# A change to a kernel

A Trainium2 kernel in raw Bass. Each change is traced through the code before it is run; then its result is given, and at the end why.

## The inputs

From the reference program:

~~~python
kernel_name = 'mk_gps_d1_gnn_r32_6d92fe'
~~~

The reference program's inputs, by name, type and shape:

~~~text
x: float32 [625, 1024]
src: int32 [10000]
dst: int32 [10000]
L0_gnn_W: float32 [4, 1024, 256]
L0_gnn_a_l: float32 [4, 256]
L0_gnn_a_r: float32 [4, 256]
L0_mix_w_qkv: float32 [1024, 3072]
L0_mix_w_o: float32 [1024, 1024]
L0_ffn_weight: float32 [1024, 1024]
L0_ffn_bias: float32 [1024]
~~~

## The kernel

This version passes the check below. Parts that the changes do not touch are left out, as marked.

~~~python
import concourse.bass as bass
from concourse import mybir
from contextlib import ExitStack
def gps_layer(nc, x, edges, a_lr, weights, ffn_weights, bias, out):
    f32, f32r, bf16 = mybir.dt.float32, mybir.dt.float32r, mybir.dt.bfloat16
    f16, i16, i32, fp8 = mybir.dt.float16, mybir.dt.int16, mybir.dt.int32, mybir.dt.float8e4
    ALU, ACT = mybir.AluOpType, mybir.ActivationFunctionType
    AX = mybir.AxisListType
    ds = bass.ds
    N, D = x.shape
    P = 125
    NT = N // P
    KT = D // 128
    HEADS, F = 4, 256
    CH = 512
    DK, PAIR = 64, 128
    NPAIR = D // PAIR
    HP = NPAIR // 2
    E = edges.shape[1]
    ET = E // P
    SEG = ET // NT
    RING = SEG // 2
    STATS = 8
    QUAD = 4
    HALF = (N + 1) // 2 + 1
    NPAD = 2 * ((N + 1) // 2)
    BASE = 4096
    GROUP_SEGS = [(0, 1), (2, 3), (4,)]
    NG = len(GROUP_SEGS)
    assert max(len(g) for g in GROUP_SEGS) * SEG * P < BASE and NT * P == N and ET * P == E
    MAGIC = 12582912.0
    NEG = -1.0e38
    NEG_FLOOR = -4.0e37
    SLOPE, LN_EPS, DEN_EPS = 0.2, 1e-5, 1e-6
    Z_CH, KV_CH = 2, 4
    N1 = N // 2 // 2 * 2
    HALVES = [(slice(0, N1), slice(0, N1)), (slice(N1 - N % 2, N), slice(N1, N))]
    ELS = 4
    RQ = (Z_CH + KV_CH) * KT
    UPS = 2 * NT
    NU = D // CH * KT
    ctx = ExitStack()
    with ctx:
        base = (nc.sbuf_base + 31) // 32 * 32
        AREA = 60480
        RAW, WHI, WLO = 126016, 134208, 142400
        KVO, CNT, MSK, ELB, GAT = 150592, 154752, 161024, 167296, 172320
        PHI, TERN, TMP, FRAW, IOTA, END = 174752, 184992, 193184, 203424, 207520, 208800
        ctx.enter_context(nc.sbuf_tensor("arena", [128, END], mybir.dt.uint8))
        def at(name, shape, dtype, offset):
            return nc.alloc_sbuf_tensor_at(name, shape, dtype, offset=base + offset)
        def sb(name, shape, dtype=f32):
            return ctx.enter_context(nc.sbuf_tensor(name, shape, dtype))
        x_sb = at("x_sb", [P, NT, D], f32, 0)
        act_hi = at("act_hi", [128, KT, N], f32r, 20480)
        act_lo = at("act_lo", [128, KT, N], f32r, 40480)
        z_hi = at("z_hi", [P, NT, D], f32r, AREA)
        z_lo = at("z_lo", [P, NT, D], f32r, AREA + 20480)
        k_sb = at("k_sb", [P, NT, CH], f32, AREA + 40960)
        v_sb = at("v_sb", [P, NT, HP, PAIR + 1], f32, AREA + 51200)
        onehot_dst = at("onehot_dst", [P, RING, NPAD], bf16, AREA)
        onehot_src = at("onehot_src", [P, RING, HALF], bf16, AREA + 20032)
        csum = at("csum", [P, NT, HALF], f32, AREA + 32768)
        row_t_sb = at("row_t_sb", [128, 2, 4, P], f32, AREA + 40960)
        alr = at("alr", [P, 2, D], f32, AREA + 48512)
        edge_i = at("edge_i", [P, 2, ET], i32, AREA + 56704)
        half_i = at("half_i", [P, 2, ET], i32, AREA + 57344)
        dst_f = at("dst_f", [P, ET], f32, AREA + 57984)
        src_half = at("src_half", [P, ET], f32, AREA + 58304)
        src_worth = at("src_worth", [P, ET], f32, AREA + 58624)
        wo_hi = at("wo_hi", [128, KT, D], f32r, AREA)
        wo_lo = at("wo_lo", [128, KT, D], f32r, AREA + 32768)
        w_raw = at("w_raw", [128, QUAD, CH], f32, RAW)
        w_hi = at("w_hi", [128, QUAD, CH], f32r, WHI)
        w_lo = at("w_lo", [128, QUAD, CH], f32r, WLO)
        tern = at("tern", [128, KT, D], fp8, TERN)
        kv_blocks = at("kv_blocks", [128, NPAIR, PAIR + 2], f32, KVO)
        counts = at("counts", [P, NT, NPAD], i16, CNT)
        no_edge = at("no_edge", [P, NT, NPAD], bf16, MSK)
        el_rows = at("el_rows", [P, 2, N], f32, ELB)
        q_t = at("q_t", [128, NPAIR, N], f32, CNT)
        packed = at("packed", [P, NG, NT, HALF], f32, GAT)
        score = at("score", [P, 2, N], f32, GAT)
        exp_a = at("exp_a", [P, N], f32, GAT + 5024)
        exp_b = at("exp_b", [P, N], f32, GAT + 7552)
        prob = at("prob", [P, 2, N], f32, GAT + 10080)
        pt_hi = at("pt_hi", [P, NT, P], f32r, GAT + 15104)
        pt_lo = at("pt_lo", [P, NT, P], f32r, GAT + 17632)
        diag = at("diag", [P, 2, NT, P], f32, FRAW)
        quant_rows = at("quant_rows", [P, 2, D], bf16, AREA)
        junk = at("junk", [P, ELS, F], f32, GAT)
        centred = at("centred", [P, NT, D], f32, RAW)
        f_raw = at("f_raw", [128, 2, CH], f32, FRAW)
        above = at("above", [128, 2, CH], fp8, IOTA)
        bias_sb = at("bias_sb", [P, D], f32, PHI)
        quant_t = at("quant_t", [128, 2, KT, 128], bf16, PHI + 4096)
        tmp = at("tmp", [P, NT, CH], f32, TMP)
        unpack = at("unpack", [P, NT, HALF], f32, TMP)
        rows = at("rows", [P, 2, D], f32, TMP)
        iota = at("iota", [P, NPAD], f16, IOTA)
        ident = sb("ident", [128, 128])
        ident_bf = sb("ident_bf", [128, 128], bf16)
        ones = sb("ones", [128, 128])
        zeros = sb("zeros", [P, CH], f16)
        bn = sb("bn", [P, 4, 6])
        mv = sb("mv", [P, 2])
        ln = sb("ln", [P, NT, 9])
        elr = sb("elr", [P, NT, 2 * HEADS])
        sm = sb("sm", [P, UPS, 6])
        ssum = sb("ssum", [P, UPS])
        rsum = sb("rsum", [P, UPS])
        den = sb("den", [P, 2, 2 * NPAIR])
        amax = sb("amax", [P, NT])
        extremes = sb("extremes", [P, NT, 6])
        abs_sum = sb("abs_sum", [128, NU + 1])
        scales = sb("scales", [128, 8])
        ps = ctx.enter_context(nc.psum_tensor("ps", [128, 8, 512], f32))
        pt_ps = ps[:, 5:8, :].rearrange("p b (c q) -> p (b c) q", q=128)
        AGG = 7
        def sem(name):
            return ctx.enter_context(nc.semaphore(name))
        edges_in, alr_in, bias_in = sem("edges_in"), sem("alr_in"), sem("bias_in")
        row_t_in = sem("row_t_in")
        x_in = [sem(f"x_in{t}") for t in range(NT)]
        raw_in = [sem(f"raw_in{s}") for s in range(QUAD)]
        f_in = [sem(f"f_in{s}") for s in range(2)]
        consts = sem("consts")
        zeros_in = sem("zeros_in")
        kv_zero = sem("kv_zero")
        idx = sem("idx")
        oh_ready, oh_used = sem("oh_ready"), sem("oh_used")
        count_done = sem("count_done")
        bank_free = sem("bank_free")
        ln_a, ln_std = sem("ln_a"), sem("ln_std")
        row_mid, row_ready, row_t = sem("row_mid"), sem("row_ready"), sem("row_t")
        act_ready = sem("act_ready")
        up = sem("up")
        w_hi_ready, w_ready = sem("w_hi_ready"), sem("w_ready")
        w_used = sem("w_used")
        proj_done = sem("proj_done")
        z_hi_ready, z_used = sem("z_hi_ready"), sem("z_used")
        el = sem("el")
        diag_ready = sem("diag_ready")
        el_ps, el_free = sem("el_ps"), sem("el_free")
        st = sem("st")
        exps = sem("exps")
        pr = sem("pr")
        pt_done, pt_hi_ready, pt_ready = sem("pt_done"), sem("pt_hi_ready"), sem("pt_ready")
        agg_done, agg_free = sem("agg_done"), sem("agg_free")
        rs = sem("rs")
        k_min, k_exp, k_ready = sem("k_min"), sem("k_exp"), sem("k_ready")
        q_done, q_min, q_exp, q_ready = sem("q_done"), sem("q_min"), sem("q_exp"), sem("q_ready")
        ones_v, kv_done, kv_free = sem("ones_v"), sem("kv_done"), sem("kv_free")
        f_abs, fscale, fs_ps = sem("f_abs"), sem("fscale"), sem("fs_ps")
        f_above, f_tern = sem("f_above"), sem("f_tern")
        num_done, at_den, at_rec, attn_ready = sem("num_done"), sem("at_den"), sem("at_rec"), sem("attn_ready")
        attn_t, attn_hi, attn_lo = sem("attn_t"), sem("attn_hi"), sem("attn_lo")
        wo_done, x1, centred_in = sem("wo_done"), sem("x1"), sem("centred_in")
        ln_b, ln_p = sem("ln_b"), sem("ln_p")
        gm, gm_ps = sem("gm"), sem("gm_ps")
        held, quant, rounded = sem("held"), sem("quant"), sem("rounded")
        quant_ps, quant_ready = sem("quant_ps"), sem("quant_ready")
        biased, ffn_done, y_ready, stored = sem("biased"), sem("ffn_done"), sem("y_ready"), sem("stored")
        LNS, LNB = 9, 10
        PARTS = [(0, CH), (CH, D)]
        LAST_PARTS = [(0, CH), (CH, CH + CH // 2), (CH + CH // 2, D)]
        NUNIT = HEADS * NT
        UNIT_STEPS = [5, 6, 7, 9, 10, 11, 12, 13, 14, 15]
        PHI_UNIT = UNIT_STEPS.index(KT + 1)
        EL_STEP = 1
        def unit(u):
            return u // NT, u % NT
        def stream_q(i):
            return RQ + i if i < QUAD else RQ + QUAD + 2 * (i - QUAD) + 1
        def stream_o(i):
            return RQ + QUAD + 2 * i if i < NU - QUAD else RQ + NU + i
        NSTREAM = RQ + 2 * NU
        EARLY = RQ + QUAD
        PB = [3, 3, 2]
        def parts_of(t):
            return LAST_PARTS if t == NT - 1 else PARTS
        def part_bank(t, i):
            return 2 * (t % 2) + i
        def quant_bank(b):
            return ps[:, 6 + b, :256].bitcast(bf16)
        block = ctx.enter_context(nc.Block())
        @block.sync
        def _(sp):
            CUTS = [(0, P // 16 * 16), (P // 16 * 16, P)]
            for lo, hi in CUTS:
                sp.dma_start(edge_i[lo:hi, :, :], edges.rearrange("a (p t) -> p a t", p=P)[lo:hi, :, :])\
                  .then_inc(edges_in, 16)
            for t in range(NT):
                for lo, hi in CUTS:
                    sp.dma_start(x_sb[lo:hi, t, :], x[t * P + lo:t * P + hi, :]).then_inc(x_in[t], 16)
            for s in range(QUAD):
                sp.dma_start(w_raw[:, s, :], weights[s]).then_inc(raw_in[s], 16)
            def load_quad(q):
                for s in range(QUAD):
                    sp.wait_ge(w_ready, q * QUAD + (s + 1 - QUAD))
                    sp.dma_start(w_raw[:, s, :], weights[ds(q * QUAD + s, 1)].rearrange("a p n -> p (a n)"))\
                      .then_inc(raw_in[s], 16)
            for s in range(2):
                sp.dma_start(f_raw[:, s, :], ffn_weights[s]).then_inc(f_in[s], 16)
            for lo, hi in CUTS:
                sp.dma_start(alr[lo:hi, :, :], bass.AP(a_lr.tensor, 0, [[0, hi - lo], [D, 2], [1, D]])).then_inc(alr_in, 16)
            with sp.Fori(1, NU // 2) as h:
                for s in range(2):
                    sp.wait_ge(f_abs, h * 2 + (s - 1))
                    sp.dma_start(f_raw[:, s, :], ffn_weights[ds(h * 2 + s, 1)].rearrange("a p n -> p (a n)"))\
                      .then_inc(f_in[s], 16)
            QA = EARLY // QUAD + 1
            assert QA % 2 == 0 and NSTREAM % (2 * QUAD) == 0
            with sp.Fori(1, QA) as q:
                load_quad(q)
            for s in range(2):
                sp.wait_ge(el_ps, 2 * 2)
                sp.dma_start(f_raw[:, s, :], ffn_weights[s]).then_inc(f_in[s], 16)
            with sp.Fori(QA // 2, NSTREAM // QUAD // 2) as h:
                for s in range(2):
                    load_quad(h * 2 + s)
                    u = h * 2 + (s + 2 - QA)
                    sp.wait_ge(f_tern, u - 1)
                    sp.dma_start(f_raw[:, s, :], ffn_weights[ds(u, 1)].rearrange("a p n -> p (a n)"))\
                      .then_inc(f_in[s], 16)
            for u in range(2 + NSTREAM // QUAD - QA, NU):
                sp.wait_ge(f_tern, u - 1)
                sp.dma_start(f_raw[:, u % 2, :], ffn_weights[u]).then_inc(f_in[u % 2], 16)
            sp.wait_ge(q_done, 1)
            for lo, hi in CUTS:
                sp.dma_start(bias_sb[lo:hi, :], bass.AP(bias.tensor, 0, [[0, hi - lo], [1, D]])).then_inc(bias_in, 16)
            for t in range(NT):
                for i, (lo, hi) in enumerate(parts_of(t)):
                    sp.wait_ge(y_ready, 2 * t + i + 1)
                    for r0, r1 in CUTS:
                        sp.dma_start(out[t * P + r0:t * P + r1, lo:hi], x_sb[r0:r1, t, lo:hi]).then_inc(stored, 16)
            sp.wait_ge(stored, 2 * 16 * (2 * NT + 1))
        @block.gpsimd
        def _(pool):
            pool.memset(zeros[:], 0.0).then_inc(zeros_in, 1)
            pool.iota(iota[:], [[1, NPAD]], base=0, channel_multiplier=0,
                      allow_small_or_imprecise_dtypes=True).then_inc(consts, 1)
            pool.memset(ones[:], 1.0).then_inc(consts, 1)
            pool.memset(ident[:], 0.0).then_inc(consts, 1)
            pool.wait_ge(consts, 3)
            pool.affine_select(out=ident[:], in_=ident[:], compare_op=ALU.not_equal, fill=1.0, base=0,
                               pattern=[[-1, 128]], channel_multiplier=1).then_inc(consts, 1)
            pool.memset(kv_blocks[:], 0.0).then_inc(kv_zero, 1)
            def lo_quad(q):
                for s in range(QUAD):
                    pool.wait_ge(w_hi_ready, q * QUAD + (s + 1))
                    pool.tensor_tensor(w_lo[:, s, :], w_raw[:, s, :], w_hi[:, s, :].bitcast(f32),
                                       ALU.subtract).then_inc(w_ready, 1)
            lo_quad(0)
            for t in range(NT):
                for b in range(2):
                    pool.wait_ge(row_t_in, 2 * t + b + 1)
                    sl = (slice(None), slice(4 * b, 4 * b + 4), slice(t * P, (t + 1) * P))
                    pool.tensor_tensor(act_lo[sl], row_t_sb[:, b, :, :], act_hi[sl].bitcast(f32),
                                       ALU.subtract).then_inc(act_ready, 1)
            with pool.Fori(1, EARLY // QUAD) as q:
                lo_quad(q)
            def lo_q(i):
                pool.wait_ge(w_hi_ready, stream_q(i) + 1)
                pool.tensor_tensor(w_lo[:, i % QUAD, :], w_raw[:, stream_q(i) % QUAD, :],
                                   w_hi[:, i % QUAD, :].bitcast(f32), ALU.subtract).then_inc(w_ready, 1)
            def lo_o(i):
                c, k = i // KT, i % KT
                pool.wait_ge(w_hi_ready, stream_o(i) + 1)
                pool.tensor_tensor(wo_lo[:, k, c * CH:(c + 1) * CH], w_raw[:, stream_o(i) % QUAD, :],
                                   wo_hi[:, k, c * CH:(c + 1) * CH].bitcast(f32),
                                   ALU.subtract).then_inc(w_ready, 1)
            for i in range(NU):
                lo_o(i)
                if i + QUAD < NU:
                    lo_q(i + QUAD)
            pool.wait_ge(bias_in, 2 * 16)
            for t in range(NT):
                pool.wait_ge(centred_in, t + 1)
                pool.tensor_tensor(x_sb[:, t, :], x_sb[:, t, :], bias_sb[:], ALU.add).then_inc(biased, 1)
        @block.scalar
        def _(act):
            def hi_unit(slot):
                act.activation(w_hi[:, slot, :], w_raw[:, slot, :], ACT.Copy).then_inc(w_hi_ready, 1)
            def row(t):
                act.wait_ge(ln_a, LNS * t + 5)
                act.activation(ln[:, t, 1:2], ln[:, t, 0:1], ACT.Sqrt).then_inc(ln_std, 1)
                if t >= 2:
                    act.wait_ge(row_t, 2 * (t - 1))
                act.activation(rows[:, t % 2, :], x_sb[:, t, :], ACT.Identity, bias=ln[:, t, 7:8]).then_inc(row_mid, 1)
                act.wait_ge(row_mid, t + 1)
                act.wait_ge(ln_a, LNS * (t + 1))
                act.activation(rows[:, t % 2, :], rows[:, t % 2, :], ACT.Identity, scale=ln[:, t, 6:7])\
                   .then_inc(row_ready, 1)
            def split_rows(t):
                for b in range(2):
                    src = pt_ps[:, 4 * b:4 * b + 4, :P]
                    act.wait_ge(row_t, 2 * t + b + 1)
                    act.activation(act_hi[:, 4 * b:4 * b + 4, t * P:(t + 1) * P], src, ACT.Copy)
                    if t >= 1:
                        act.wait_ge(act_ready, 2 * (t - 1) + b + 1)
                    act.activation(row_t_sb[:, b, :, :], src, ACT.Copy).then_inc(row_t_in, 1)
            def copy_counts(g):
                for nt in range(NT):
                    act.wait_ge(count_done, g * NT + nt + 1)
                    act.activation(packed[:, g, nt, :], ps[:P, nt, :HALF], ACT.Copy).then_inc(bank_free, 1)
            def abs_of(pair):
                for u in (2 * pair, 2 * pair + 1):
                    act.wait_ge(f_in[u % 2], 16 * (u // 2 + 1))
                    act.activation(f_raw[:, u % 2, :], f_raw[:, u % 2, :], ACT.Abs,
                                   accum_out=abs_sum[:, u:u + 1]).then_inc(f_abs, 1)
            row(0)
            for s in range(QUAD):
                act.wait_ge(raw_in[s], 16)
                hi_unit(s)
            row(1)
            abs_of(0)
            for t in range(NT):
                split_rows(t)
                if t + 2 < NT:
                    abs_of(t * 2 + 1)
                    row(t + 2)
                    abs_of(t * 2 + 2)
                elif t + 2 == NT:
                    abs_of(NU // 2 - 1)
                if t in (0, 2):
                    copy_counts(t // 2)
            copy_counts(2)
            def step_split(ci, k, q):
                s = k % QUAD
                act.wait_ge(raw_in[s], q * 16 + 16)
                if k < KT - 1:
                    act.wait_ge(w_used, ci * (KT - 1) + (k + 1))
                else:
                    act.wait_ge(proj_done, ci * NT + NT)
                hi_unit(s)
            with act.Fori(0, Z_CH) as c:
                for k in range(KT - 1):
                    step_split(c, k, c * 2 + (k // QUAD + 1))
                for nt in range(NT):
                    act.wait_ge(proj_done, c * NT + (nt + 1))
                    act.wait_ge(z_used, c * NT + (nt + 1))
                    act.activation(tmp[:, nt, :], ps[:P, nt, :], ACT.Copy).then_inc(bank_free, 1)
                step_split(c, KT - 1, c * 2 + 2)
                for nt in range(NT):
                    act.wait_ge(bank_free, (c + NG) * NT + (nt + 1))
                    act.activation(z_hi[:, nt, ds(c * CH, CH)], tmp[:, nt, :], ACT.Copy).then_inc(z_hi_ready, 1)
            def copy_k(j):
                for nt in range(NT):
                    act.wait_ge(proj_done, (j * 2 + Z_CH) * NT + (nt + 1))
                    act.wait_ge(k_ready, j * NT + (nt + 1))
                    act.activation(tmp[:, nt, :], ps[:P, nt, :], ACT.Copy).then_inc(bank_free, 1)
            def exp_k(j):
                for nt in range(NT):
                    act.wait_ge(k_min, j * NT + (nt + 1))
                    act.activation(k_sb[:, nt, :], k_sb[:, nt, :], ACT.Exp).then_inc(k_exp, 1)
            def exps_of(u, un):
                b = u % 2
                act.wait_ge(st, un * 6 + 6)
                act.wait_ge(pr, un * 2 + 1)
                act.activation(exp_a[:], score[:, b, :], ACT.Exp, bias=sm[:, u, 2:3]).then_inc(exps, 1)
                act.activation(exp_b[:], score[:, b, :], ACT.Exp, bias=sm[:, u, 3:4], scale=SLOPE).then_inc(exps, 1)
            with act.Fori(0, 2) as j:
                for g in range(2 * KT):
# ... lines 365 to 379 left out
                    elif g == 2 * KT - 1:
                        for nt in range(NT):
# ... lines 382 to 384 left out
                            act.activation(v_sb[:, nt, :, 0:PAIR],
                                           ps[:P, nt, :].rearrange("p (r f) -> p r f", f=PAIR),
                                           ACT.Copy).then_inc(bank_free, 1)
                    ci = j * 2 + (Z_CH + g // KT)
                    step_split(ci, g % KT, ci * 2 + (g % KT // QUAD + 1))
                    if g == KT - 1:
                        exp_k(j)
            def hi_at(dst, pos):
                act.wait_ge(raw_in[pos % QUAD], 16 * (pos // QUAD + 1))
                act.activation(dst, w_raw[:, pos % QUAD, :], ACT.Copy).then_inc(w_hi_ready, 1)
            def hi_q(i):
                if i + QUAD < NU:
                    if i % 2 == 0:
                        act.wait_ge(w_used, (Z_CH + KV_CH) * (KT - 1) + i // 2 + 1)
                    else:
                        act.wait_ge(q_done, i + 1)
                    hi_at(w_hi[:, i % QUAD, :], stream_q(i + QUAD))
            def exp_q(r):
                for h, (_, kept) in enumerate(HALVES):
                    act.wait_ge(q_min, 2 * r + h + 1)
                    act.activation(q_t[:, r, kept], q_t[:, r, kept], ACT.Exp).then_inc(q_exp, 1)
            def attn_hi_part(t, b):
                act.wait_ge(attn_t, 2 * t + b + 1)
                act.activation(act_hi[:, 4 * b:4 * b + 4, t * P:(t + 1) * P],
                               ps[:, 4 + b, :].rearrange("p (c q) -> p c q", q=128)[:, :, :P],
                               ACT.Copy).then_inc(attn_hi, 1)
            act.wait_ge(agg_done, NUNIT + 1)
# ... lines 412 to 419 left out
            def second_ln(t):
                act.wait_ge(ln_b, LNB * t + 2)
                act.activation(ln[:, t, 1:2], ln[:, t, 0:1], ACT.Sqrt).then_inc(ln_std, 1)
                act.wait_ge(ln_b, LNB * t + 5)
                act.activation(centred[:, t, :], x_sb[:, t, :], ACT.Identity, bias=ln[:, t, 7:8]).then_inc(centred_in, 1)
# ... lines 425 to 431 left out
            def round_rows(t, h):
                act.wait_ge(quant, 2 * t + h + 1)
                if t >= 2 and h == 0:
                    act.wait_ge(quant_ps, 2 * (t - 1))
                act.activation(quant_rows[:, t % 2, h * CH:(h + 1) * CH], rows[:, t % 2, h * CH:(h + 1) * CH],
                               ACT.Copy, bias=-MAGIC).then_inc(rounded, 1)
            def copy_quant_t(t, b):
                act.wait_ge(quant_ps, 2 * t + b + 1)
                if t >= 2:
                    act.wait_ge(ffn_done, 2 * (t - 1))
                act.activation(quant_t[:, t % 2, 4 * b:4 * b + 4, :P],
                               quant_bank(b).rearrange("p (c q) -> p c q", q=128)[:, :, :P],
                               ACT.Copy).then_inc(quant_ready, 1)
# ... lines 445 to 455 left out
        def _(dve):
            def rstd_step(i, c, signal, n, stride=1):
                if i > 0:
                    dve.wait_ge(signal, n + stride * (i - 1) + 1)
                if i == 0:
                    dve.reciprocal(c[:, 2:3], c[:, 1:2]).then_inc(signal, 1)
                elif i == 1:
                    dve.scalar_tensor_tensor(c[:, 3:4], c[:, 2:3], c[:, 0:1], c[:, 2:3],
                                             ALU.mult, ALU.mult).then_inc(signal, 1)
                elif i == 2:
                    dve.tensor_scalar(c[:, 4:5], c[:, 3:4], -0.5, 1.5, ALU.mult, ALU.add).then_inc(signal, 1)
                else:
                    dve.tensor_tensor(c[:, 6:7], c[:, 4:5], c[:, 2:3], ALU.mult).then_inc(signal, 1)
# ... lines 469 to 477 left out
            def onehots(n, s):
                dve.wait_ge(oh_used, n * SEG + (s + 1))
                dve.tensor_scalar(onehot_dst[:, s % RING, :], iota[:], dst_f[:, ds(n * SEG + s, 1)], None,
                                  ALU.is_equal).then_inc(oh_ready, 1)
                dve.tensor_scalar(onehot_src[:, s % RING, :], iota[:, :HALF], src_half[:, ds(n * SEG + s, 1)],
                                  src_worth[:, ds(n * SEG + s, 1)], ALU.is_equal, ALU.mult).then_inc(oh_ready, 1)
            def statistics(n, step):
                row = x_sb[:, ds(n, 1), :].rearrange("p a d -> p (a d)")
                c = ln[:, ds(n, 1), :].rearrange("p a d -> p (a d)")
                if step < 2:
                    if step == 0:
# ... lines 489 to 501 left out
            def segment(n, rows_at):
                for s in range(SEG):
                    steps = [(t, s - first) for t, first in rows_at if 0 <= s - first < STATS]
                    for t, step in steps:
                        if step == 2:
                            dve.wait_ge(ln_a, t * LNS + 2)
                    onehots(n, s)
                    for t, step in steps:
                        statistics(t, step)
# ... lines 511 to 517 left out
            ups = 0
            dve.wait_ge(bank_free, NG * NT)
            for g in range(NG):
                pk, un, cs = packed[:, g, :, :], unpack[:], csum[:]
                dve.tensor_scalar(un, pk, -BASE / 2.0 + 48.0, 1.0 / BASE, ALU.add, ALU.mult).then_inc(up, 1)
# ... lines 523 to 528 left out
                if g == 0:
                    dve.tensor_copy(cs, un).then_inc(up, 1)
                elif g < NG - 1:
                    dve.tensor_tensor(cs, cs, un, ALU.add).then_inc(up, 1)
                else:
# ... lines 534 to 536 left out
                dve.wait_ge(up, ups)
            for g in range(1, NG - 1):
                dve.tensor_tensor(packed[:, 0, :, :], packed[:, 0, :, :], packed[:, g, :, :], ALU.add).then_inc(up, 1)
                ups += 1
                dve.wait_ge(up, ups)
            dve.tensor_tensor(counts[:, :, 0:NPAD:2], packed[:, 0, :, :NPAD // 2],
                              packed[:, NG - 1, :, :NPAD // 2], ALU.add).then_inc(up, 1)
            ups += 1
            dve.wait_ge(up, ups)
# ... lines 546 to 551 left out
            def take_z(c):
                for nt in range(NT):
                    for a in range(2):
                        for side in range(2):
                            if a == 0 and side == 0:
                                dve.wait_ge(bank_free, (c + NG) * NT + (nt + 1))
                                dve.wait_ge(el, (c * NT + nt) * ELS + 1)
                            col = side * HEADS + 2 * c + a
# ... lines 560 to 567 left out
            def diagonals(j):
                for a in range(2):
                    if j > 0:
                        dve.wait_ge(el_ps, a + 1)
                    col = 2 * j + a
                    dve.tensor_tensor(diag[:, a, :, :],
                                      ident[:P, :P].rearrange("p (a q) -> p a q", a=1).broadcast_to([P, NT, P]),
                                      elr[:, :, col:col + 1].broadcast_to([P, NT, P]), ALU.mult).then_inc(diag_ready, 1)
            take_z(0)
            dve.wait_ge(fs_ps, 1)
            dve.tensor_scalar(scales[:, 0:1], ps[:, 7, 0:1], 1.0 / (D * D), None, ALU.mult).then_inc(fscale, 1)
            diagonals(0)
            dve.wait_ge(fscale, 2)
# ... lines 581 to 589 left out
            def phi_min(j, nt):
                dve.wait_ge(bank_free, (j * 2 + (Z_CH + NG)) * NT + (nt + 1))
                dve.tensor_scalar(k_sb[:, nt, :], tmp[:, nt, :], 0.0, None, ALU.min).then_inc(k_min, 1)
            def phi_end(j, nt):
                dve.wait_ge(k_exp, j * NT + (nt + 1))
                dve.scalar_tensor_tensor(k_sb[:, nt, :], tmp[:, nt, :], 1.0, k_sb[:, nt, :],
                                         ALU.add, ALU.max).then_inc(k_ready, 1)
            def scores(u, j):
# ... lines 598 to 600 left out
                s0 = un * 6
                dve.tensor_scalar(er, elr[:, dt, ds(j * 2 + (HEADS + a), 1)], 0.0, None, ALU.add).then_inc(st, 1)
                dve.tensor_tensor_reduce(
                    out=score[:, u % 2, :], in0=no_edge[:, dt, :N],
# ... lines 605 to 615 left out
            def probs(u, j):
                a, dt = unit(u)
                un = j * UPS + u
                dve.wait_ge(exps, un * 2 + 2)
                dve.tensor_tensor(exp_a[:], exp_a[:], exp_b[:], ALU.max).then_inc(pr, 1)
                dve.wait_ge(pr, un * 2 + 2)
                dve.tensor_tensor_reduce(out=prob[:, u % 2, :], in0=exp_a[:], in1=counts[:, dt, :N], scale=1.0,
                                         scalar=0.0, op0=ALU.mult, op1=ALU.add,
                                         accum_out=ssum[:, u:u + 1]).then_inc(pr, 1)
            def take(u, j):
                un = j * UPS + u
                dve.wait_ge(pt_hi_ready, un + 1)
                dve.tensor_tensor(pt_lo[:], pt_ps[:P, 0:NT, :P], pt_hi[:].bitcast(f32),
                                  ALU.subtract).then_inc(pt_ready, 1)
            def add_gat(u, j):
                a, dt = unit(u)
                un = j * UPS + u
                dve.tensor_scalar(rsum[:, u:u + 1], ssum[:, u:u + 1], 1e-30, None, ALU.max).then_inc(rs, 1)
                dve.wait_ge(rs, un * 2 + 1)
                dve.reciprocal(rsum[:, u:u + 1], rsum[:, u:u + 1]).then_inc(rs, 1)
                dve.wait_ge(rs, un * 2 + 2)
                dve.wait_ge(agg_done, un + 2)
                cols = ds(j * 2 * F + a * F, F)
                dve.scalar_tensor_tensor(x_sb[:, dt, cols], ps[:P, AGG, :F], rsum[:, u:u + 1],
                                         x_sb[:, dt, cols], ALU.mult, ALU.add).then_inc(agg_free, 1)
            with dve.Fori(0, 2) as j:
# ... lines 642 to 658 left out
                for b in range(2):
                    dve.wait_ge(kv_done, j * 2 + (b + 2))
                    dve.wait_ge(kv_zero, 1)
                    for h in range(2):
                        rws = slice(h * DK, (h + 1) * DK)
                        src = ps[rws, 5 + b, :2 * (PAIR + 1)].rearrange("p (r f) -> p r f", f=PAIR + 1)
                        dst = kv_blocks[rws, ds(j * HP + 2 * b, 2), :]
                        dve.tensor_copy(dst[:, :, h * DK:(h + 1) * DK], src[:, :, h * DK:(h + 1) * DK]).then_inc(kv_free, 1)
                        dve.tensor_copy(dst[:, :, PAIR + h:PAIR + h + 1], src[:, :, PAIR:PAIR + 1]).then_inc(kv_free, 1)
            def ternary(u):
                b, c, k = u % 2, u // KT, u % KT
                dve.wait_ge(f_in[b], 16 * ((NU + u) // 2 + 1))
                if u >= 2:
                    dve.wait_ge(f_tern, u - 1)
                dve.tensor_scalar(above[:, b, :], f_raw[:, b, :], scales[:, 1:2], None, ALU.is_gt,
                                  saturate=False).then_inc(f_above, 1)
                dve.wait_ge(f_above, u + 1)
                dve.scalar_tensor_tensor(tern[:, k, c * CH:(c + 1) * CH], f_raw[:, b, :], scales[:, 2:3],
                                         above[:, b, :], ALU.is_lt, ALU.subtract,
                                         saturate=False).then_inc(f_tern, 1)
# ... lines 679 to 695 left out
            def num_of(b):
                return ps[:P, 7 - b, :PB[b] * (PAIR + 2)].rearrange("p (r f) -> p r f", f=PAIR + 2)
            def den_of(t, b):
                return den[:, t % 2, 6 * b:6 * b + 2 * PB[b]].rearrange("p (r h) -> p r h", h=2)
            def attn_split(t, b):
                dve.wait_ge(attn_hi, 2 * t + b + 1)
                sl = (slice(None), slice(4 * b, 4 * b + 4), slice(t * P, (t + 1) * P))
                dve.tensor_tensor(act_lo[sl], ps[:, 4 + b, :].rearrange("p (c q) -> p c q", q=128)[:, :, :P],
                                  act_hi[sl].bitcast(f32), ALU.subtract).then_inc(attn_lo, 1)
            def q_ps(r, h):
                cols, kept = HALVES[h]
                return ps[:, 2 * (r % 2) + h, kept.start - cols.start:kept.stop - cols.start]
            for r in range(NPAIR):
                ternary(r)
# ... lines 710 to 723 left out
            def minimum(t, i):
                lo, hi = parts_of(t)[i]
                dve.tensor_reduce(extremes[:, t, 2 * i + 1:2 * i + 2], x_sb[:, t, lo:hi], axis=AX.X,
                                  op=ALU.min).then_inc(x1, 1)
            def second_ln(t):
# ... lines 729 to 731 left out
                for i, (lo, hi) in enumerate(parts):
                    p = 2 * t + i
                    dve.wait_ge(wo_done, p + 1)
                    dve.tensor_tensor_reduce(out=x_sb[:, t, lo:hi], in0=ps[:P, part_bank(t, i), :hi - lo],
                                             in1=x_sb[:, t, lo:hi], scale=1.0, scalar=-3.0e38,
                                             op0=ALU.add, op1=ALU.max,
# ... lines 738 to 761 left out
                dve.tensor_reduce(c[:, 8:9], extremes[:, t, :2 * np_], axis=AX.X, op=ALU.max,
                                  apply_absolute_value=True).then_inc(ln_b, 1)
                rstd_step(2, c, ln_b, n + 3, 2)
                dve.wait_ge(ln_b, n + 8)
# ... lines 766 to 768 left out
                    dve.tensor_tensor(amax[:, 0:1], c[:, 8:9], c[:, 6:7], ALU.mult).then_inc(ln_b, 1)
                else:
                    dve.scalar_tensor_tensor(amax[:, t:t + 1], c[:, 8:9], c[:, 6:7], amax[:, t - 1:t],
                                             ALU.mult, ALU.max).then_inc(ln_b, 1)
            attention(0, [2])
            attn_split(0, 1)
            for t in range(NT):
                if t + 1 < NT:
                    attention(t + 1, range(3))
                    attn_split(t + 1, 0)
                    attn_split(t + 1, 1)
                    for u in (2 * t, 2 * t + 1):
                        ternary(NPAIR + u)
                second_ln(t)
            dve.wait_ge(gm_ps, 1)
            dve.reduce_max(scales[:P, 6:7], ps[:P, 4, :P], axis=AX.X).then_inc(gm, 1)
            dve.wait_ge(gm, 1)
            dve.tensor_scalar(scales[:P, 3:4], scales[:P, 6:7], 1.0 / 127.0, None, ALU.mult).then_inc(gm, 1)
            dve.wait_ge(gm, 2)
            dve.reciprocal(scales[:P, 4:5], scales[:P, 3:4]).then_inc(gm, 1)
            dve.wait_ge(gm, 3)
            dve.tensor_scalar(ln[:, :, 5], ln[:, :, 6], scales[:P, 4:5], None, ALU.mult).then_inc(gm, 1)
            dve.wait_ge(gm, 4)
            def quantise(t):
                for step, h in [(0, 0), (1, 0), (0, 1), (1, 1)] if t == 0 else [(0, 0), (0, 1), (1, 0), (1, 1)]:
                    half = slice(h * CH, (h + 1) * CH)
                    if step == 0:
                        dve.wait_ge(centred_in, t + 1)
                        dve.tensor_scalar(rows[:, t % 2, half], centred[:, t, half],
                                          ln[:, t, 5:6], 127.0, ALU.mult, ALU.min).then_inc(held, 1)
                    else:
                        dve.wait_ge(held, 2 * t + h + 1)
                        dve.tensor_scalar(rows[:, t % 2, half], rows[:, t % 2, half],
                                          -128.0, MAGIC, ALU.max, ALU.add).then_inc(quant, 1)
            def finish(t):
                dve.wait_ge(biased, t + 1)
                for i, (lo, hi) in enumerate(parts_of(t)):
                    dve.wait_ge(ffn_done, 2 * t + i + 1)
                    dve.scalar_tensor_tensor(x_sb[:, t, lo:hi], ps[:P, part_bank(t, i), :hi - lo],
                                             scales[:P, 5:6], x_sb[:, t, lo:hi],
                                             ALU.mult, ALU.add).then_inc(y_ready, 1)
            quantise(0)
            dve.scalar_tensor_tensor(scales[:P, 5:6], scales[:P, 3:4], -1.0, scales[:P, 0:1],
                                     ALU.mult, ALU.mult).then_inc(gm, 1)
            quantise(1)
            dve.wait_ge(gm, 5)
            for t in range(NT):
                if t + 2 < NT:
                    dve.wait_ge(rounded, 1 + 2 * (t + 1))
                    quantise(t + 2)
                finish(t)
        @block.tensor
        def _(pe):
            def three_pass(dst, a, b, first, last):
                pe.matmul(dst, a[0], b[0], start=first, stop=False)
                pe.matmul(dst, a[0], b[1], start=False, stop=False)
                return pe.matmul(dst, a[1], b[0], start=False, stop=last)
            def keep_clock(n):
                for _ in range(n):
                    pe.matmul(ps[:P, 5, :], zeros[:, :P], zeros[:], start=True, stop=True)
            def row_transposes(n):
                pe.wait_ge(row_ready, n + 1)
                for b in range(2):
                    if n > 0:
                        pe.wait_ge(row_t_in, 2 * (n - 1) + b + 1)
                    for c in range(4):
                        last = pe.transpose(pt_ps[:, 4 * b + c, :P],
                                            rows[:, n % 2, (4 * b + c) * 128:(4 * b + c + 1) * 128], ident[:P, :P])
                    last.then_inc(row_t, 1)
            def edge_tiles(q, opens=False):
                for s in range(RING):
                    pe.wait_ge(oh_ready, q * (2 * RING) + (2 * s + 2))
                    for nt in range(NT):
                        if opens and s == 0 and q > 0:
                            pe.wait_ge(bank_free, (g - 1) * NT + nt + 1)
                        last = pe.matmul(ps[:P, nt, :HALF], onehot_dst[:, s, nt * P:(nt + 1) * P],
                                         onehot_src[:, s, :], start=opens and s == 0, stop=False)
                    last.then_inc(oh_used, 1)
            pe.wait_ge(zeros_in, 1)
            keep_clock(6)
            pe.sem_inc(oh_used, RING)
            pe.wait_ge(consts, 4)
            for g, segs in enumerate(GROUP_SEGS):
                for n in segs:
                    if n > 0:
                        row_transposes(n - 1)
                    if n > segs[0]:
                        with pe.Fori(2 * n, 2 * n + 2) as q:
                            edge_tiles(q)
                    else:
                        edge_tiles(2 * n, opens=True)
                        if n == NT - 1:
                            row_transposes(n)
                        edge_tiles(2 * n + 1)
                for nt in range(NT):
                    pe.matmul(ps[:P, nt, :2], zeros[:, :P], zeros[:, :2], start=False, stop=True)\
                      .then_inc(count_done, 1)
            pe.wait_ge(act_ready, 2 * NT)
            def step(ci, k, unit_no, slot):
                pe.wait_ge(w_ready, unit_no)
                for nt in range(NT):
                    if k == 0:
                        pe.wait_ge(bank_free, (ci + NG - 1) * NT + (nt + 1))
                    rws = slice(nt * P, (nt + 1) * P)
                    last = three_pass(ps[:P, nt, :], (act_hi[:, k, rws], act_lo[:, k, rws]),
                                      (w_hi[:, slot, :], w_lo[:, slot, :]), k == 0, k == KT - 1)
                    if k == KT - 1:
                        last.then_inc(proj_done, 1)
                if k < KT - 1:
                    last.then_inc(w_used, 1)
            pe.wait_ge(fscale, 1)
            pe.matmul(ps[:, 7, 0:1], ones[:], abs_sum[:, NU:NU + 1], start=True, stop=True).then_inc(fs_ps, 1)
            with pe.Fori(0, Z_CH) as c:
                for k in range(KT):
                    step(c, k, c * KT + (k + 1), k % QUAD)
            pe.sem_inc(kv_done, 1)
            pe.sem_inc(agg_done, 1)
            pe.sem_inc(agg_free, 1)
            pe.sem_inc(kv_free, 1)
            with pe.Fori(0, 2) as j:
                for g in range(2 * KT):
                    u = UNIT_STEPS.index(g) if g in UNIT_STEPS else None
                    if u is not None:
                        a, dt = unit(u)
                        un = j * UPS + u
                        pe.wait_ge(pr, un * 2 + 3)
                        for s in range(NT):
                            last = pe.transpose(pt_ps[:P, s, :P], prob[:, u % 2, s * P:(s + 1) * P], ident[:P, :P])
                        last.then_inc(pt_done, 1)
                    ci = j * 2 + (Z_CH + g // KT)
                    step(ci, g % KT, ci * KT + (g % KT + 1), g % QUAD)
                    if g == EL_STEP:
                        for a in range(2):
                            pe.wait_ge(diag_ready, j * 2 + (a + 1))
                            if a == 0:
                                pe.wait_ge(kv_free, j * 8 + 1)
                            else:
                                pe.wait_ge(agg_free, j * UPS + 1)
                                pe.wait_ge(fscale, 2)
                            for s in range(NT):
                                last = pe.matmul(pt_ps[:P, a * NT + s, :P], ones[:P, :P], diag[:, a, s, :],
                                                 start=True, stop=True)
                            last.then_inc(el_ps, 1)
                    if u is not None:
                        pe.wait_ge(pt_ready, un + 1)
                        pe.wait_ge(agg_free, un + 1)
                        cols = ds(j * 2 * F + a * F, F)
                        for s in range(NT):
                            last = three_pass(ps[:P, AGG, :F], (pt_hi[:, s, :], pt_lo[:, s, :]),
                                              (z_hi[:, s, cols], z_lo[:, s, cols]), s == 0, s == NT - 1)
                        last.then_inc(agg_done, 1)
                pe.wait_ge(bank_free, (j * 2 + (Z_CH + 1 + NG)) * NT + NT)
                pe.wait_ge(k_ready, j * NT + 2 * NT)
                for b in range(2):
                    for r in range(2):
                        pr_ = 2 * b + r
                        for nt in range(NT):
                            last = pe.matmul(ps[:, 5 + b, r * (PAIR + 1):(r + 1) * (PAIR + 1)],
                                             k_sb[:, nt, pr_ * PAIR:(pr_ + 1) * PAIR], v_sb[:, nt, pr_, :],
                                             start=nt == 0, stop=nt == NT - 1)
                    last.then_inc(kv_done, 1)
            def numerator(t, b):
                if t > 0 and b < 2:
                    pe.wait_ge(attn_ready, 6 * t)
                elif t > 0:
                    pe.wait_ge(attn_lo, 2 * t)
                for r in range(3 * b, 3 * b + PB[b]):
                    if t == 0:
                        pe.wait_ge(q_ready, 2 * r + 1)
                    elif t == 1 and r == 0:
                        pe.wait_ge(q_ready, 2 * NPAIR)
                    i = r - 3 * b
                    last = pe.matmul(ps[:P, 7 - b, i * (PAIR + 2):(i + 1) * (PAIR + 2)],
                                     q_t[:, r, t * P:(t + 1) * P], kv_blocks[:, r, :], start=True, stop=True)
                last.then_inc(num_done, 1)
            def attn_transposes(t, b):
                pe.wait_ge(attn_ready, 6 * t + 4 + 2 * b)
                if t > 0:
                    pe.wait_ge(attn_lo, 2 * t - 1 + b)
                for c in range(4):
                    last = pe.transpose(ps[:, 4 + b, c * 128:c * 128 + P],
                                        rows[:, t % 2, (4 * b + c) * 128:(4 * b + c + 1) * 128], ident[:P, :P])
                last.then_inc(attn_t, 1)
            for i in range(NU):
                r, slot = i // 2, i % QUAD
                pe.wait_ge(w_ready, stream_q(i) + 1)
                for c in range(4):
                    k = 4 * (i % 2) + c
                    blk = slice(c * 128, (c + 1) * 128)
                    for h, (cols, _) in enumerate(HALVES):
                        if k == 0 and r >= 2:
                            pe.wait_ge(q_ready, 2 * (r - 2) + h + 1)
                        last = three_pass(ps[:, 2 * (r % 2) + h, :cols.stop - cols.start],
                                          (w_hi[:, slot, blk], w_lo[:, slot, blk]),
                                          (act_hi[:, k, cols], act_lo[:, k, cols]), k == 0, k == KT - 1)
                        if k == KT - 1:
                            last.then_inc(q_done, 1)
                if i % 2 == 0:
                    last.then_inc(w_used, 1)
                if i == 8:
                    pe.wait_ge(kv_free, 2 * 8 + 1)
                    pe.wait_ge(agg_free, NUNIT + 1)
                    numerator(0, 0)
                elif i == 12:
                    numerator(0, 1)
                elif i == 14:
                    attn_transposes(0, 0)
            def product(t, i, k0, k1):
                lo, hi = parts_of(t)[i]
                for k in range(k0, k1):
                    if t == 0:
                        pe.wait_ge(w_ready, stream_o(lo // CH * KT + k) + 1)
                    if k % 4 == 0:
                        pe.wait_ge(attn_lo, 2 * t + k // 4 + 1)
                    if k == 0:
                        if t < 2:
                            pe.wait_ge(q_ready, 2 * NPAIR - 2 + 2 * t)
                        else:
                            pe.wait_ge(x1, 3 * (2 * (t - 2) + i % 2) + 1 if i < 2 else 3 * 2 * (t - 1) + 1)
                    rws = slice(t * P, (t + 1) * P)
                    last = three_pass(ps[:P, part_bank(t, i), :hi - lo], (act_hi[:, k, rws], act_lo[:, k, rws]),
                                      (wo_hi[:, k, lo:hi], wo_lo[:, k, lo:hi]), k == 0, k == KT - 1)
                if k1 == KT:
# ... lines 992 to 1019 left out
            pe.wait_ge(ln_b, LNB * NT)
            pe.matmul(ps[:P, 4, :P], amax[:, NT - 1:NT].broadcast_to([P, P]), ident[:P, :P],
                      start=True, stop=True).then_inc(gm_ps, 1)
            def quant_transposes(t, b):
                pe.wait_ge(rounded, 1 + 2 * t + b + 1)
                if t > 0:
                    pe.wait_ge(quant_ready, 2 * (t - 1) + b + 1)
                for c in range(4):
                    last = pe.transpose(quant_bank(b)[:, c * 128:c * 128 + P],
                                        quant_rows[:, t % 2, (4 * b + c) * 128:(4 * b + c + 1) * 128],
                                        ident_bf[:P, :P])
                last.then_inc(quant_ps, 1)
            def ffn(t, i, k0, k1):
                lo, hi = parts_of(t)[i]
                if t >= 2 and k0 == 0:
                    pe.wait_ge(y_ready, 2 * (t - 2) + i + 1)
                for k in range(k0, k1):
                    if k % H == 0:
                        pe.wait_ge(quant_ready, 2 * t + k // H + 1)
                    last = pe.matmul(ps[:P, part_bank(t, i), :hi - lo], quant_t[:, t % 2, k, :P],
                                     tern[:, k, lo:hi], start=k == 0, stop=k == KT - 1)
                if k1 == KT:
                    last.then_inc(ffn_done, 1)
# ... lines 1043 to 1060 left out
def _units(w):
    rows, cols = w.shape
    return w.reshape(rows // 128, 128, cols // 512, 512).transpose(2, 0, 1, 3).reshape(-1, 128, 512)
# ... lines 1064 to 1084 left out
def kernel(x, src, dst, L0_gnn_W, L0_gnn_a_l, L0_gnn_a_r, L0_mix_w_qkv, L0_mix_w_o, L0_ffn_weight, L0_ffn_bias):
# ... lines 1086 to 1094 left out
    args = [nc.dram_tensor(k, v.shape, mybir.dt.from_np(v.dtype), kind="ExternalInput").ap()
            for k, v in arrays.items()]
    out = nc.dram_tensor("out_0", x.shape, mybir.dt.float32, kind="ExternalOutput").ap()
# ... lines 1098 to 1101 left out
~~~

## The check

Each version is built for the chip and then run in the instruction-level simulator with its race detector on. The run must end, and the outputs must be finite and agree with the reference within bounds. A version can fail by a data race, a semaphore race, a deadlock, NaN or inf, wrong values, a read of memory that it has not written, or a refusal by the build. The simulator fills memory that was never written with NaN and refuses most reads of bytes that still belong to an earlier tile.

## Change 1, to the kernel above

~~~diff
--- before.py
+++ after.py
@@ -102,6 +102,7 @@
         ident_bf = sb("ident_bf", [128, 128], bf16)
         ones = sb("ones", [128, 128])
         zeros = sb("zeros", [P, CH], f16)
+        bki = sb("bki", [P, 8], i32)
         bn = sb("bn", [P, 4, 6])
         mv = sb("mv", [P, 2])
         ln = sb("ln", [P, NT, 9])
@@ -237,6 +238,7 @@
             sp.wait_ge(stored, 2 * 16 * (2 * NT + 1))
         @block.gpsimd
         def _(pool):
+            pool.memset(bki[:], 1)
             pool.memset(zeros[:], 0.0).then_inc(zeros_in, 1)
             pool.iota(iota[:], [[1, NPAD]], base=0, channel_multiplier=0,
                       allow_small_or_imprecise_dtypes=True).then_inc(consts, 1)
@@ -876,6 +878,9 @@
                         last.then_inc(proj_done, 1)
                 if k < KT - 1:
                     last.then_inc(w_used, 1)
+            bk = nc.values_load_multi_w_load_instructions(bki[0:1, 0:4], engines=[mybir.EngineType.PE], min_val=0, max_val=4)[1]
+            for b_ in bk:
+                pe.matmul(ps[:P, ds(b_, 1), :HALF], zeros[:, 0:P], zeros[:, :HALF], start=True, stop=True)
             pe.wait_ge(fscale, 1)
             pe.matmul(ps[:, 7, 0:1], ones[:], abs_sum[:, NU:NU + 1], start=True, stop=True).then_inc(fs_ps, 1)
             with pe.Fori(0, Z_CH) as c:
~~~

### Trace

1. Hunks in order.
 - Hunk 1 allocates `bki`, [P, 8] i32, 32 bytes per partition.
 - Hunk 2 puts `pool.memset(bki[:], 1)` first on the gpsimd queue, with no increment.
 - Hunk 3, on the tensor queue after `step` is defined and before `pe.wait_ge(fscale, 1)`, loads four registers from `bki[0:1, 0:4]`. It then issues four zero matmuls into `ps[:P, ds(b_, 1), :HALF]` with `start=True, stop=True`.

2. Sizes. P = 125 and five segments give NT = 5, so N = 625, NPAD = 626 and HALF = 314. D = 1024 gives KT = 8, NU = 16; UPS = 2 * NT = 10.

3. Space. The arena ends at 208800. The `sb` tensors, each padded to 32 bytes, are 512+256+512+1024+96+32+192+160+256+64+64+128+32+128+96+32 = 3584. The sum is 212384, and `bki` makes it 212416. The Trainium skill gives about 208 KiB usable, 212992 bytes, so 576 bytes remain before whatever `nc.sbuf_base` adds. An increase of 32 bytes gives no evident refusal.

4. Is `bki` written before the tensor engine reads it? Its memset carries no increment, but the next instruction on that queue is `pool.memset(zeros[:], 0.0).then_inc(zeros_in, 1)`. The Trainium skill says each Q7 core takes its instructions in strict FIFO order and that an instruction completes only when all eight cores are done. Partition 0 belongs to core 0, which finishes its share of `bki` before its share of `zeros`. The tensor queue has `pe.wait_ge(zeros_in, 1)` and later `pe.wait_ge(act_ready, 2 * NT)`, both ahead of the load. The value read is 1 in all four columns, within 0..4.

5. Operands of the matmul. `zeros` is [125, 512] f16; the stationary slice has 125 columns and the moving slice 314. The output is fp32, 314 words, inside one 2 KiB bank. All four `b_` equal 1, so every added matmul writes bank 1, partitions 0 to 124, columns 0 to 313, and clears that bank's written bits.

6. Who else uses bank 1 then? The last count group is g = 2, segment 4. After its edge tiles, `pe.matmul(ps[:P, nt, :2], ...).then_inc(count_done, 1)` raises `count_done` to 11..15. The scalar queue's `copy_counts(2)` waits for `g * NT + nt + 1`, 12 for bank 1. It then reads `ps[:P, nt, :HALF]` into `packed` and raises `bank_free` to 12.

7. Is that read finished before the added write? The waits on the tensor queue between the last count matmul and the added ones amount to `pe.wait_ge(act_ready, 2 * NT)`, value 10. `act_ready` is raised by gpsimd after `row_t_in`, whose tenth increment comes from `split_rows(4)`. The scalar code runs `split_rows(4)` and only afterwards `copy_counts(2)`, so `act_ready` = 10 says nothing about the copies. The last `row_transposes(n)` even sits between `edge_tiles(2 * n)` and `edge_tiles(2 * n + 1)`, so the value 10 can arrive while segment 4 is still being counted.

8. Could `bank_free` close it? The wait that protects these banks is in `step`: `pe.wait_ge(bank_free, (ci + NG - 1) * NT + (nt + 1))`. For c = 0, nt = 1 this is (0+2)*5+2 = 12, exactly the copy in step 6. It comes after the added matmuls. The opening wait for group 2, `(g - 1) * NT + nt + 1` = 7 for bank 1, covers only group 1's copy. `pe.wait_ge(fscale, 1)` also comes after. The register load waits on no scalar copy in the printed code.

9. Consequence. Once `count_done` reaches 15, the tensor engine may write bank 1 while the scalar engine reads bank 0 or bank 1. Where it gets in first, the group 2 counts of destination tile 1 become zero; where both overlap, it is a collision on one bank and quadrant, which the Trainium skill says the hardware does not arbitrate.

10. Later use. `step` opens bank 1 with `k == 0` as start, so leftover zeros and bits do no harm to the projection. The four added matmuls among themselves are on one in-order engine, and no semaphore count changes, so no hang follows.

11. Forecast. The `bki` read closes through `zeros_in`. The write to bank 1 against the read by `copy_counts(2)` has no ordering in either direction, on any schedule, and the race detector should report it first. Lost counts would be the second symptom. A data race on PSUM is expected.

Verdict before the run: it fails with a data race (chance of passing: 4 in 100).

### Result

The version failed with a data race.

~~~text
PsumBankConflict: PSUM bank conflict (core 0): Activation READ(ps) and the earlier PE WRITE(ps) both use PSUM bank 1, partitions 0-31, and nothing orders them: the earlier instruction is PE instruction #465 and engine Activation is only synchronized with PE instructions through #458.
Prior Instruction I-3632 :  PE Matmult out=[dt.float32@ps_set:R[PE_tmp_3630][[4096, 125], [1, 314]]] in=[dt.float16@zeros_set:[[512, 125], [1, 314]], dt.float16@zeros_set:[[512, 125], [1, 125]]] start_tensor_calc=True stop_tensor_calc=True tile_size=(128, 128) tile_position=(0, 0) 
Current Instruction I-619 : ACT Activation wait:S[count_done]>=12 out=[dt.float32@packed_77_set+3454:[[4710, 125], [1, 314]]] in=[dt.float32@ps_set+512:[[4096, 125], [1, 314]], 0, 1, 0] func=ActivationFunctionType.Copy  update:S[bank_free]++1
~~~

## Trying a fix

Steps 6 to 9 found this: Activation I-619, waiting only on count_done>=12, is the bank 1 copy_counts(2) read; PE #465, I-3632, is an added matmul. The loaded index may be 0 to 4, so the repair needs all five copies finished before any added write: bank_free 15.

~~~diff
--- before.py
+++ after.py
@@ -880,4 +880,5 @@
                     last.then_inc(w_used, 1)
             bk = nc.values_load_multi_w_load_instructions(bki[0:1, 0:4], engines=[mybir.EngineType.PE], min_val=0, max_val=4)[1]
+            pe.wait_ge(bank_free, NG * NT)
             for b_ in bk:
                 pe.matmul(ps[:P, ds(b_, 1), :HALF], zeros[:, 0:P], zeros[:, :HALF], start=True, stop=True)
~~~

The three calls of copy_counts raise bank_free to exactly 15, and its next increments follow proj_done, so the wait is reachable and clean. Every scalar read of banks 0 to 4 then precedes the added matmuls, and count_done precedes it, so no cycle forms. The remaining risk is the bki memset without its own increment; the run had already passed the register load without a report, so that risk is small. Chance of passing: 93 in 100.

The patched version passed the check.

The pass confirms the order between the copies and the added matmuls; the patched version was not run on a chip. The patch cures the fault. It also makes the projection's first write to bank 0 wait for `bank_free` at 15, where `step` asks for 11 only; the line that first raises `fscale` is left out, so whether that wait already lasted as long is open. "needs all five" holds for the declared range; `bki` holds 1, so 12 would do. "Every scalar read" is false: copies into `tmp` come later. The wait could also stand inside the added loop.

## Why change 1 failed

The deciding rule is the Trainium skill's, on its PSUM page: accesses of two engines to one bank and quadrant must be ordered by a semaphore. Before the change, the `bank_free` waits in `step` stood ahead of the next writes to the counted banks; the added matmuls write bank 1 before those waits. On a chip harm depends on timing: a collision raises an error and mostly returns wrong read data, and a write that lands first zeroes counts (not run).

The trace in hindsight. The forecast was right. Steps 6 to 8 decided it, and they hold. The patched version's pass settles, for the build and the simulator, the space sum of step 3, which left `nc.sbuf_base` open, the `bki` read of step 4 and the operands of step 5, as the added line touches none of them.

To carry over. When an access is added to a PSUM bank and quadrant that another engine also reads or writes, check that semaphores order the two. To put added matmuls after a read, their queue must wait for an increment raised by that read or by something ordered after it; a wait on work that the reader's engine did before the read does not cover the read.
